# A change to a kernel

A Trainium2 kernel in Tile for eight cores. Each change is traced through the code before it is run; then its result is given, and at the end why.

## The inputs

From the reference program:

~~~python
kernel_name = 'mk_seq_postln_d1_jaxref_r4_318cc2'
_drawn_inputs = setup_float32
def setup_float32(seed: int=0):
    np.random.seed(seed)
    _w = jnp.asarray
    def _L0_attn_setup():
        import jax, jax.numpy as jnp
        import numpy as np
        key = jax.random.key(0)
        ks = jax.random.split(key, 5)
        B, S, D = (1, 1024, 512)
        H, Dh = (16, 128)
        scale = 1.0 / np.sqrt(D).astype(np.float32)
        return {'x': jax.random.normal(ks[0], (B, S, D), dtype=jnp.float32), 'W_K': jax.random.normal(ks[1], (H, Dh, D), dtype=jnp.float32) * scale, 'W_Q': jax.random.normal(ks[2], (H, Dh, D), dtype=jnp.float32) * scale, 'W_V': jax.random.normal(ks[3], (H, Dh, D), dtype=jnp.float32) * scale, 'W_O': jax.random.normal(ks[4], (D, H * Dh), dtype=jnp.float32) * scale}
    _L0_attn_in = _L0_attn_setup()
    def _L0_ffn_setup():
        import jax, jax.numpy as jnp
        import numpy as np
        B, T = (1, 128)
        DIM = 512
        MOE_INTER = 352
        N_EXPERTS = 64
        TOPK = 6
        N_SHARED = 2
        SHARED_INTER = N_SHARED * MOE_INTER
        CAPACITY = 128
        ROUTE_SCALE = 1.0
        key = jax.random.key(0)
        ks = jax.random.split(key, 8)
        def w(k, shape, fan_in):
            return jax.random.normal(k, shape, jnp.float32) * fan_in ** (-0.5)
        return {'x': jax.random.normal(ks[0], (B, T, DIM), jnp.float32), 'gate_w': w(ks[1], (N_EXPERTS, DIM), DIM), 'w1': w(ks[2], (N_EXPERTS, MOE_INTER, DIM), DIM), 'w2': w(ks[3], (N_EXPERTS, DIM, MOE_INTER), MOE_INTER), 'w3': w(ks[4], (N_EXPERTS, MOE_INTER, DIM), DIM), 'sw1': w(ks[5], (SHARED_INTER, DIM), DIM), 'sw2': w(ks[6], (DIM, SHARED_INTER), SHARED_INTER), 'sw3': w(ks[7], (SHARED_INTER, DIM), DIM)}
    _L0_ffn_in = _L0_ffn_setup()
    _d = {'L0_attn_x': _L0_attn_in['x'], 'L0_attn_W_K': _L0_attn_in['W_K'], 'L0_attn_W_Q': _L0_attn_in['W_Q'], 'L0_attn_W_V': _L0_attn_in['W_V'], 'L0_attn_W_O': _L0_attn_in['W_O'], 'L0_ffn_gate_w': _L0_ffn_in['gate_w'], 'L0_ffn_w1': _L0_ffn_in['w1'], 'L0_ffn_w2': _L0_ffn_in['w2'], 'L0_ffn_w3': _L0_ffn_in['w3'], 'L0_ffn_sw1': _L0_ffn_in['sw1'], 'L0_ffn_sw2': _L0_ffn_in['sw2'], 'L0_ffn_sw3': _L0_ffn_in['sw3']}
    _x0 = _d['L0_attn_x']
    _d['L0_attn_x'] = jax.random.normal(jax.random.fold_in(jax.random.key(0), 1), (1, 2048, 512), dtype=_x0.dtype)
    del _x0
    return _d
def setup_float32(seed=0):
    import zlib
    import numpy as np
    out = dict(_drawn_inputs(seed))
    spreads = {}
    factors = {}
    for name, (base, spread) in spreads.items():
        noise = np.random.default_rng([zlib.crc32(name.encode()), seed]).standard_normal(out[name].shape)
        drawn = base * np.exp(spread * noise) if base else spread * noise
        out[name] = jnp.asarray(drawn.astype(out[name].dtype))
    for name, factor in factors.items():
        out[name] = (out[name] * factor).astype(out[name].dtype)
    return out
def setup_inputs():
    return {k: jnp.asarray(v).astype(jnp.bfloat16) for k, v in setup_float32(0).items()}
~~~

## The kernel

This version passes the check below. Parts that the changes do not touch are left out, as marked.

~~~python
import concourse.bass as bass
import concourse.tile as tile
from concourse import mybir
from concourse.kernels.custom_comms.operand import get_peer_info
from concourse.libnrt import ArmIdentity, PhysicalAddress, logical_to_physical_core_id
AX = ("core_a", "core_b", "hbm")
BF = mybir.dt.bfloat16
F32 = mybir.dt.float32
I32 = mybir.dt.int32
U32 = mybir.dt.uint32
ACT = mybir.ActivationFunctionType
OP = mybir.AluOpType
AXX = mybir.AxisListType.X
ET = mybir.EngineType
SAFE_LO, SAFE_HI = 1e-20, 1e30
RG = [list(range(8))]
def input_shard_spec():
    return {
        "L0_attn_W_K": (AX, None, None),
        "L0_attn_W_Q": (AX, None, None),
        "L0_attn_W_V": (AX, None, None),
        "L0_attn_W_O": (None, AX),
# ... lines 23 to 28 left out
    }
def root_routes():
    routes, incs = {}, {}
    for k in range(128):
        arm = ArmIdentity(k, n=128)
        rank = arm.logical % 8
        root = logical_to_physical_core_id(arm.logical - rank)
        peer = get_peer_info(arm.pa, PhysicalAddress.from_phys(root))
        routes[k] = (rank, peer)
        if rank:
            incs[root] = incs.get(root, 0) + bin(peer.peer_dma_mask).count("1")
    return routes, incs
def kernel(tc, ins, outs):
    nc = tc.nc
# ... lines 43 to 45 left out
    WK, WQ, WV, WO = (ins["L0_attn_W_" + s] for s in "KQVO")
# ... lines 47 to 52 left out
    with ExitStack() as st:
        cst = st.enter_context(tc.tile_pool(name="cst", bufs=1))
        ps_b = st.enter_context(tc.tile_pool(name="ps_b", bufs=4, space=bass.MemoryType.PSUM))
        ps_z = st.enter_context(tc.tile_pool(name="ps_z", bufs=4, space=bass.MemoryType.PSUM))
        dr = st.enter_context(tc.tile_pool(name="dr", bufs=1, space=bass.MemoryType.DRAM))
        wk = st.enter_context(tc.tile_pool(name="wk", bufs=1))
        wn = st.enter_context(tc.tile_pool(name="wn", bufs=3))
        pp = st.enter_context(tc.tile_pool(name="pp", bufs=4))
        ident = cst.tile([128, 128], BF, name="ident")
        nc.gpsimd.memset(ident[:], 1.0)
        nc.gpsimd.affine_select(out=ident[:], in_=ident[:], compare_op=OP.is_equal, fill=0.0, base=0,
                                pattern=[[-1, 128]], channel_multiplier=1)
        evac_n = [0]
        def evac(o, i):
            evac_n[0] += 1
            if evac_n[0] % 2:
                nc.vector.tensor_copy(o, i)
            else:
                nc.scalar.copy(o, i)
        wq_ns = []
        for j, W in enumerate((WQ, WK, WV)):
            wq_ns.append(wn.tile([128, 2, 512], BF, name="wq_n%d" % j, tag="a1"))
            (nc.scalar if j % 2 == 0 else nc.sync).dma_start(out=wq_ns[j][:], in_=W.rearrange("h p d -> p h d"))
        x_sbs = [cst.tile([128, 8, 512], BF, name="x_sb%d" % i, tag="big%d" % i) for i in range(2)]
        for j in range(8):
            (nc.scalar if j % 2 else nc.sync).dma_start(out=x_sbs[j // 4][:, 2 * (j % 4):2 * (j % 4) + 2, :],
                              in_=x[256 * j:256 * (j + 1), :].rearrange("(t p) d -> p t d", p=128))
        wo_n = wn.tile([128, 4, 256], BF, name="wo_n", tag="a3")
        nc.scalar.dma_start(out=wo_n[:], in_=WO.rearrange("(a p) f -> p a f", p=128))
        s1_n = wn.tile([88, 2, 512], BF, name="s1_n", tag="a3")
        nc.scalar.dma_start(out=s1_n[:, 0, :], in_=SW1[:, :])
        nc.scalar.dma_start(out=s1_n[:, 1, :], in_=SW3[:, :])
        s2_n = wn.tile([128, 4, 88], BF, name="s2_n", tag="a2")
        nc.scalar.dma_start(out=s2_n[:], in_=SW2.rearrange("(a p) f -> p a f", p=128))
        gw_n = wn.tile([64, 512], BF, name="gw_n", tag="a2")
        nc.scalar.dma_start(out=gw_n[:], in_=GW[:, :])
        x_own = cst.tile([128, 2, 512], BF, name="x_own", tag="x_own")
        for c in range(2):
            nc.sync.dma_start(out=x_own[:, c, :], in_=x[bass.ds(pid * 128 + c * 1024, 128), :])
        Xd = dr.tile([2048, 512], BF, name="Xd")
        Pd = dr.tile([2176, 512], BF, name="Pd")
        triu = cst.tile([128, 128], BF, name="triu")
# ... lines 95 to 97 left out
        mhalf = cst.tile([128, 1], F32, name="mhalf")
        nc.gpsimd.memset(mhalf[:], -0.5)
        onef = cst.tile([128, 1], F32, name="onef")
        nc.gpsimd.memset(onef[:], 1.0)
        ones = cst.tile([128, 128], BF, name="ones")
        nc.gpsimd.memset(ones[:], 1.0)
        io16 = cst.tile([128, 16], F32, name="io16")
        nc.gpsimd.iota(io16[:], pattern=[[1, 16]], base=0, channel_multiplier=0, allow_small_or_imprecise_dtypes=True)
        tok2 = cst.tile([128, 2], F32, name="tok2")
        nc.gpsimd.iota(tok2[:], pattern=[[1, 2]], base=0, channel_multiplier=2, allow_small_or_imprecise_dtypes=True)
        qpos = cst.tile([128, 16], F32, name="qpos")
        nc.gpsimd.iota(qpos[:], pattern=[[128, 16]], base=0, channel_multiplier=1, allow_small_or_imprecise_dtypes=True)
        t256 = cst.tile([128, 8, 64], BF, name="t256")
        nc.gpsimd.iota(t256[:], pattern=[[256, 8], [0, 64]], base=0, channel_multiplier=0, allow_small_or_imprecise_dtypes=True)
        dump = cst.tile([128, 1], F32, name="dump")
        nc.gpsimd.iota(dump[:], pattern=[[0, 1]], base=2048, channel_multiplier=1, allow_small_or_imprecise_dtypes=True)
        bd = cst.tile([128, 8, 8], F32, name="bd")
# ... lines 115 to 119 left out
        hm = cst.tile([128, 16], F32, name="hm")
# ... lines 121 to 124 left out
        wT = cst.tile([128, 3, 4, 256], BF, name="wT")
        for j in range(3):
            t = ps_b.tile([128, 4, 256], BF, name="tr", tag="b")
            for h in range(2):
                for dk in range(4):
                    nc.tensor.transpose(t[:, dk, h * 128:(h + 1) * 128], wq_ns[j][:, h, dk * 128:(dk + 1) * 128], ident[:])
            evac(wT[:, j, :, :], t[:])
        xTs = [cst.tile([128, 4, 1024], BF, name="xT%d" % i, tag="big%d" % (2 + i)) for i in range(2)]
        def xpose(tt):
            t = ps_b.tile([128, 4, 256], BF, name="tr", tag="b")
            for a in range(2):
                for dk in range(4):
                    nc.tensor.transpose(t[:, dk, a * 128:(a + 1) * 128], x_sbs[tt // 4][:, 2 * (tt % 4) + a, dk * 128:(dk + 1) * 128], ident[:])
            evac(xTs[tt // 4][:, :, (tt % 4) * 256:(tt % 4 + 1) * 256], t[:])
        qT = cst.tile([128, 2, 2048], BF, name="qT", tag="big5")
        kT = cst.tile([128, 2, 2048], BF, name="kT", tag="big6")
        v1 = cst.tile([128, 16, 2, 129], BF, name="v1", tag="big7")
        nc.vector.memset(v1[:, :, :, 128:129], 1.0)
        def qkv(g):
            for j, dst in ((0, qT), (1, kT)):
                for h in range(2):
                    m = ps_b.tile([128, 512], F32, name="mm", tag="b")
                    for dk in range(4):
                        nc.tensor.matmul(m[:], lhsT=wT[:, j, dk, h * 128:(h + 1) * 128],
                                         rhs=xTs[g // 2][:, dk, (g % 2) * 512:(g % 2 + 1) * 512], start=dk == 0, stop=dk == 3)
                    evac(dst[:, h, g * 512:(g + 1) * 512], m[:])
            for tp in range(2):
                m = ps_b.tile([128, 2, 256], F32, name="mm", tag="b")
                for a in range(2):
                    t = g * 4 + tp * 2 + a
                    for dk in range(4):
                        nc.tensor.matmul(m[:, a, :], lhsT=xTs[t // 8][:, dk, (t % 8) * 128:(t % 8 + 1) * 128], rhs=wT[:, 2, dk, :],
                                         start=dk == 0, stop=dk == 3)
                t0 = g * 4 + tp * 2
                evac(v1[:, t0:t0 + 2, :, 0:128], m[:].rearrange("p a (h e) -> p a h e", h=2))
        SC = 1.0 / float(128.0) ** 0.5
        zTs = [cst.tile([128, 8, 2, 128], BF, name="zT%d" % c, tag="zT%d" % c) for c in range(2)]
        rsums = [cst.tile([128, 2, 8], F32, name="rsum%d" % c) for c in range(2)]
        flags = {}
        def guard_flag(c):
            ok = wk.tile([128, 2, 16], F32, name="ok")
            okc = wk.tile([128, 1], F32, name="okc")
            rs = rsums[c][:].rearrange("p h t -> p (h t)")
            nc.vector.tensor_scalar(ok[:, 0, :], rs, SAFE_LO, None, op0=OP.is_ge)
            nc.vector.scalar_tensor_tensor(ok[:, 1, :], rs, SAFE_HI, ok[:, 0, :], op0=OP.is_le, op1=OP.mult, accum_out=okc[:])
            m = ps_b.tile([128, 512], F32, name="mm", tag="b")
            nc.tensor.matmul(m[0:1, 0:1], lhsT=okc[:], rhs=onef[:], start=True, stop=True)
            flags[c] = cst.tile([1, 1], I32, name="cnt%d" % c)
            nc.vector.tensor_copy(flags[c][:], m[0:1, 0:1])
        def guard(c):
            v = nc.values_load(flags[c][:], min_val=0, max_val=2048)
            with tc.If(v < 2048):
                for h in range(2):
                    with tc.For_i(0, 8, 1) as qt:
                        safe_attn(c, h, qt)
        def safe_attn(c, h, qt):
            nch = 2 * c + 2
            mx = wk.tile([128, 4], F32, name="mx")
            nb = wk.tile([128, 1], F32, name="nb")
            thr = wk.tile([128, 1], F32, name="thr")
            nc.vector.tensor_copy(thr[:], qpos[:, bass.ds(qt + c * 8, 1)])
            rm = wk.tile([128, 2, 512], F32, name="rm", tag="zr")
            r, mk = rm[:, 0, :], rm[:, 1, :]
            def scores(j):
                s = ps_b.tile([128, 512], F32, name="s", tag="b")
                nc.tensor.matmul(s[:], lhsT=qT[:, h, bass.ds(qt * 128 + c * 1024, 128)], rhs=kT[:, h, j * 512:(j + 1) * 512],
                                 start=True, stop=True)
                nc.gpsimd.iota(mk, pattern=[[1, 512]], base=j * 512, channel_multiplier=0, allow_small_or_imprecise_dtypes=True)
                nc.vector.tensor_scalar(mk, mk, thr[:], -3e38, op0=OP.is_gt, op1=OP.mult)
                nc.vector.tensor_tensor(r, s[:], mk, op=OP.add)
# ... lines 195 to 198 left out
            z = ps_z.tile([128, 2, 256], F32, name="z", tag="z")
            for j in range(nch):
                scores(j)
                nc.vector.tensor_scalar(r, r, nb[:], None, op0=OP.subtract)
                P = pp.tile([128, 512], BF, name="P")
                nc.scalar.activation(P[:], r, ACT.Exp, scale=SC)
                t = ps_b.tile([128, 4, 128], BF, name="tr", tag="b")
                for a in range(4):
                    nc.tensor.transpose(t[:, a, :], P[:, a * 128:(a + 1) * 128], ident[:])
                PT = pp.tile([128, 512], BF, name="P")
                nc.vector.tensor_copy(PT[:], t[:].rearrange("p a q -> p (a q)"))
                for a in range(4):
                    k = 4 * j + a
                    nc.tensor.matmul(z[:, 0, 0:129], lhsT=PT[:, a * 128:(a + 1) * 128], rhs=v1[:, k, h, :],
                                     start=k == 0, stop=k == 4 * nch - 1)
            nc.vector.reciprocal(nb[:], z[:, 0, 128:129])
            zn = pp.tile([128, 512], BF, name="P")
            nc.vector.tensor_scalar(zn[:, 0:128], z[:, 0, 0:128], nb[:], None, op0=OP.mult)
            t = ps_b.tile([128, 4, 128], BF, name="tr", tag="b")
            nc.tensor.transpose(t[:, 0, :], zn[:, 0:128], ident[:])
            nc.vector.tensor_copy(zTs[c][:, bass.ds(qt, 1), h, :], t[:, 0:1, :])
        def attn(g, h):
            c = g // 2
            zz = [ps_z.tile([128, 2, 256], F32, name="z", tag="z") for _ in range(2)]
            kts = list(range(4 * g, 4 * g + 4)) + list(range(4 * g))
            for kt in kts:
                off = max(0, kt - 4 * g) * 128
                s = ps_b.tile([128, 512], F32, name="s", tag="b")
                nc.tensor.matmul(s[:, off:512], lhsT=kT[:, h, kt * 128:(kt + 1) * 128],
                                 rhs=qT[:, h, g * 512 + off:(g + 1) * 512], start=True, stop=True)
                P = pp.tile([128, 512], BF, name="P")
                nc.scalar.activation(P[:, off:512], s[:, off:512], ACT.Exp, scale=SC)
                if kt >= 4 * g:
                    nc.gpsimd.affine_select(out=P[:, off:off + 128], in_=P[:, off:off + 128], compare_op=OP.is_ge,
                                            fill=0.0, base=0, pattern=[[1, 128]], channel_multiplier=-1)
                for qt in range(off // 128, 4):
                    last = kts[-1] if g > 0 else 4 * g + qt
                    nc.tensor.matmul(zz[qt // 2][:, qt % 2, 0:129], lhsT=P[:, qt * 128:(qt + 1) * 128], rhs=v1[:, kt, h, :],
                                     start=kt == 4 * g and qt % 2 == 0, stop=kt == last, skip_group_check=True)
            zn = wk.tile([128, 4, 128], BF, name="zn", bufs=2)
            for i in range(2):
                rec = wk.tile([128, 2], F32, name="rec", bufs=2)
                rs = rsums[c][:, h, (g % 2) * 4 + 2 * i:(g % 2) * 4 + 2 * i + 2]
                nc.vector.tensor_copy(rs, zz[i][:, :, 128])
                nc.vector.reciprocal(rec[:], rs)
                nc.vector.tensor_tensor(zn[:, 2 * i:2 * i + 2, :], zz[i][:, :, 0:128],
                                        rec[:].unsqueeze(2).to_broadcast([128, 2, 128]), op=OP.mult)
            t = ps_b.tile([128, 4, 128], BF, name="tr", tag="b")
            for qt in range(4):
                nc.tensor.transpose(t[:, qt, :], zn[:, qt, :], ident[:])
            r0 = (g % 2) * 4
            nc.vector.tensor_copy(zTs[c][:, r0:r0 + 4, h, :], t[:])
        for tt in range(4):
            xpose(tt)
        for g in range(2):
            qkv(g)
        pk = cst.tile([128, 2240], BF, name="pk", tag="pk")
        nc.gpsimd.memset(pk[:, 1728:2240], 0.0)
        for a2 in range(1):
            t = ps_b.tile([128, 2, 512], BF, name="tr", tag="b")
            for h in range(2):
                for a in range(4):
                    nc.tensor.transpose(t[:, h, a * 128:(a + 1) * 128], wo_n[:, a, h * 128:(h + 1) * 128], ident[:])
            evac(pk[:, 0:1024].rearrange("p (h d) -> p h d", h=2), t[:])
            t = ps_b.tile([128, 2, 4, 88], BF, name="tr", tag="b")
            for w in range(2):
                for dk in range(4):
                    nc.tensor.transpose(t[:, w, dk, :], s1_n[:, w, dk * 128:(dk + 1) * 128], ident[0:88, 0:88])
            evac(pk[:, 1024:1728].rearrange("p (w k i) -> p w k i", w=2, k=4), t[:])
            t = ps_b.tile([128, 512], BF, name="tr", tag="b")
            for a in range(4):
                nc.tensor.transpose(t[0:88, a * 128:(a + 1) * 128], s2_n[:, a, :], ident[:])
            evac(pk[0:88, 1728:2240], t[0:88, :])
        wpk = cst.tile([128, 8, 2240], BF, name="wpk", tag="wpk")
        with tc.collective(replica_groups=RG, shared_outs=[wpk[:]], sems=1, stream="w") as cc:
            inc = cc.remote_dma_broadcast_einops(wpk[:], pk[:], remote_sem=cc.sems[0], repeat="R p f -> S p R f")
            cc.wait_inc(cc.sems[0], inc, acquire=[wpk[:]])
        gwT = cst.tile([128, 4, 64], BF, name="gwT")
        t = ps_b.tile([128, 4, 64], BF, name="tr", tag="b")
        for dk in range(4):
            nc.tensor.transpose(t[:, dk, :], gw_n[:, dk * 128:(dk + 1) * 128], ident[0:64, 0:64])
        evac(gwT[:], t[:])
        x1 = cst.tile([128, 2, 512], F32, name="x1", tag="pk")
        x1T = cst.tile([128, 4, 2, 128], BF, name="x1T")
        ABs = []
        Ms = []
        def layernorm(dst, src, tag):
            stt = wk.tile([128, 6], F32, name="st")
            nc.vector.bn_stats(stt[:], src)
            mv = wk.tile([128, 2], F32, name="mv")
            nc.vector.bn_aggr(mv[:], stt[:])
            rs = wk.tile([128, 1], F32, name="rs")
            nc.vector.tensor_scalar(rs[:], mv[:, 1:2], 1e-5, None, op0=OP.add)
            nc.gpsimd.tensor_tensor(rs[:], rs[:], mhalf[:], op=OP.pow)
            nc.vector.tensor_scalar(dst, src, mv[:, 0:1], rs[:], op0=OP.subtract, op1=OP.mult)
        zrs = {}
        def send_z(c):
            zr = zrs[c] = wk.tile([128, 8, 2, 128], BF, name="zr")
            with tc.collective(replica_groups=RG, shared_outs=[zr[:]], sems=1, stream="z%d" % c) as cc:
                inc = cc.remote_dma_broadcast_einops(
                    zr[:].rearrange("p r h t -> p r (h t)"), zTs[c][:].rearrange("p s h t -> p s (h t)"),
                    remote_sem=cc.sems[0], rearrange="R p S f -> S p R f")
                cc.wait_inc(cc.sems[0], inc, acquire=[zr[:]])
        xbs = {}
        def oproj(c):
            zr = zrs[c]
            m = ps_b.tile([128, 512], F32, name="mm", tag="b")
            for s in range(8):
                for h in range(2):
                    nc.tensor.matmul(m[:], lhsT=zr[:, s, h, :], rhs=wpk[:, s, h * 512:(h + 1) * 512],
                                     start=s == 0 and h == 0, stop=s == 7 and h == 1)
            r = wk.tile([128, 512], F32, name="res")
            nc.vector.tensor_tensor(r[:], m[:], x_own[:, c, :], op=OP.add)
            layernorm(x1[:, c, :], r[:], "a%d" % c)
            xb = xbs[c] = wk.tile([128, 512], BF, name="xb")
            nc.vector.tensor_copy(xb[:], x1[:, c, :])
            with tc.collective(replica_groups=RG, shared_outs=[Xd[:]], sems=1, stream="x%d" % c) as cc:
                inc = cc.remote_dma_broadcast_einops(
                    Xd[:].rearrange("(r p c) f -> p r c f", p=128, c=2)[:, :, c, :], xb[:],
                    remote_sem=cc.sems[0], repeat="R p f -> S p R f", exact_deps=True)
                cc.wait_inc(cc.sems[0], inc, acquire=[Xd[:]])
        Ges = {}
        def router(c):
            xb = xbs[c]
            t = ps_b.tile([128, 4, 128], BF, name="tr", tag="b")
            for dk in range(4):
                nc.tensor.transpose(t[:, dk, :], xb[:, dk * 128:(dk + 1) * 128], ident[:])
            nc.scalar.copy(x1T[:, :, c, :], t[:])
            m = ps_b.tile([128, 512], F32, name="mm", tag="b")
            for dk in range(4):
                nc.tensor.matmul(m[:, 0:64], lhsT=x1T[:, dk, c, :], rhs=gwT[:, dk, :], start=dk == 0, stop=dk == 3)
            lg = wk.tile([128, 64], F32, name="lg")
            nc.vector.tensor_copy(lg[:], m[:, 0:64])
            t8 = wk.tile([128, 8], F32, name="t8")
            nc.vector.max(t8[:], lg[:])
            nm = wk.tile([128, 1], F32, name="nm")
            nc.vector.tensor_scalar(nm[:], t8[:, 0:1], -1.0, None, op0=OP.mult)
            ex = wk.tile([128, 64], F32, name="ex")
            sm = wk.tile([128, 1], F32, name="sm")
            nc.scalar.activation(ex[:], lg[:], ACT.Exp, bias=nm[:], accum_out=sm[:])
            rc = wk.tile([128, 1], F32, name="rc")
            nc.vector.reciprocal(rc[:], sm[:])
            nc.vector.tensor_scalar(ex[:], ex[:], rc[:], 1e-30, op0=OP.mult, op1=OP.max)
            G = wk.tile([128, 64], BF, name="G")
            nc.vector.scalar_tensor_tensor(G[:], lg[:], t8[:, 5:6], ex[:], op0=OP.is_ge, op1=OP.mult)
            m = ps_b.tile([128, 512], BF, name="tr", tag="b")
            nc.tensor.transpose(m[0:64, 0:128], G[:], ident[:])
            GT = wk.tile([64, 128], BF, name="GT")
            nc.vector.tensor_copy(GT[:], m[0:64, 0:128])
            Ge = Ges[c] = wk.tile([8, 8, 128], BF, name="Ge")
            with tc.collective(replica_groups=RG, shared_outs=[Ge[:]], sems=1, stream="g%d" % c) as cc:
                inc = cc.remote_dma_broadcast_einops(Ge[:], GT[:], remote_sem=cc.sems[0],
                                                     rearrange="R (S e) t -> S e R t")
                cc.wait_inc(cc.sems[0], inc, acquire=[Ge[:]])
        def slots(c):
            Ge = Ges[c]
            m = ps_b.tile([128, 512], BF, name="tr", tag="b")
            for T in range(8):
                nc.tensor.transpose(m[:, T * 8:(T + 1) * 8], Ge[:, T, :], ident[0:8, 0:8])
            M = cst.tile([128, 64], BF, name="M%d" % c)
            nc.vector.tensor_scalar(M[:], m[:, 0:64], 0.0, None, op0=OP.is_gt)
            Gt = wk.tile([128, 64], F32, name="Gt")
            nc.scalar.copy(Gt[:], m[:, 0:64])
            Ms.append(M)
            m = ps_b.tile([128, 512], F32, name="mm", tag="b")
            first = True
            if c == 1:
                for T in range(8):
                    nc.tensor.matmul(m[:, 0:64], lhsT=ones[:], start=first, stop=False, skip_group_check=True,
                                     rhs=Ms[0][:, T * 8:(T + 1) * 8].unsqueeze(1).to_broadcast([128, 8, 8]))
                    first = False
            nc.tensor.matmul(m[:, 0:64], lhsT=triu[:], rhs=M[:], start=first, stop=False, skip_group_check=True)
            for T in range(7):
                k = 7 - T
                nc.tensor.matmul(m[:, (T + 1) * 8:64], lhsT=ones[:], start=False, stop=T == 6, skip_group_check=True,
                                 rhs=M[:, T * 8:(T + 1) * 8].unsqueeze(1).to_broadcast([128, k, 8]))
            pf = wk.tile([128, 64], F32, name="pf")
            nc.vector.tensor_scalar(pf[:], M[:], -4096.0, 4095.0, op0=OP.mult, op1=OP.add)
            pi = wk.tile([128, 64], I32, name="pi")
            nc.vector.tensor_tensor(pi[:], pf[:], m[:, 0:64], op=OP.add)
            hi = wk.tile([128, 64], I32, name="hi")
            lo = wk.tile([128, 64], I32, name="lo")
            nc.vector.tensor_scalar(lo[:], pi[:], 7, None, op0=OP.bitwise_and)
            nc.vector.tensor_scalar(hi[:], pi[:], 3, None, op0=OP.arith_shift_right)
            B = wk.tile([128, 8, 4, 64], BF, name="B%d" % c, bufs=1)
            B0 = B[:, :, 0, :].rearrange("p t (e l) -> p t e l", e=8)
            nc.vector.tensor_tensor(B0, lo[:].rearrange("p (t e) -> p t e", t=8).unsqueeze(3).to_broadcast([128, 8, 8, 8]),
                                    io16[:, 0:8].unsqueeze(1).unsqueeze(1).to_broadcast([128, 8, 8, 8]), op=OP.is_equal)
            A = wk.tile([128, 64, 16], BF, name="A%d" % c, bufs=1)
            nc.vector.tensor_tensor(A[:], hi[:].unsqueeze(2).to_broadcast([128, 64, 16]),
                                    io16[:].unsqueeze(1).to_broadcast([128, 64, 16]), op=OP.is_equal)
            nc.vector.tensor_scalar(B[:, :, 1, :], B[:, :, 0, :], tok2[:, c:c + 1], None, op0=OP.mult)
            nc.vector.tensor_tensor(B[:, :, 2, :], B[:, :, 0, :], t256[:], op=OP.mult)
            nc.vector.tensor_tensor(B[:, :, 3, :].rearrange("p t (e l) -> p t e l", e=8), B0,
                                    Gt[:].rearrange("p (t e) -> p t e", t=8).unsqueeze(3).to_broadcast([128, 8, 8, 8]), op=OP.mult)
            ABs.append((A, B))
        zero = wk.tile([128, 512], BF, name="xg", bufs=8)
        nc.gpsimd.memset(zero[:], 0.0)
        nc.sync.dma_start(out=Pd[:].rearrange("(a p) f -> p a f", p=128),
                          in_=zero[:].unsqueeze(1).to_broadcast([128, 17, 512]))
        w13T, w2T = {}, {}
        def wexp(e):
            a1 = wn.tile([128, 2, 2, 512], BF, name="a1")
            a3 = wn.tile([96, 2, 512], BF, name="a3")
            a2 = wn.tile([128, 4, 352], BF, name="a2")
            for w, W in enumerate((W1, W3)):
                nc.sync.dma_start(out=a1[:, w, :, :], in_=W[e, 0:256, :].rearrange("(a p) d -> p a d", p=128))
                nc.sync.dma_start(out=a3[:, w, :], in_=W[e, 256:352, :])
            nc.sync.dma_start(out=a2[:], in_=W2[e].rearrange("(a p) i -> p a i", p=128))
            tE = cst.tile([128, 4352], BF, name="wE%d" % e, tag="big%d" % e)
            t13 = tE[:, 0:2816].rearrange("p (w k i) -> p w k i", w=2, k=4)
            t2 = tE[:, 2816:4352].rearrange("p (c d) -> p c d", c=3)
            for w in range(2):
                t = ps_b.tile([128, 4, 256], BF, name="tr", tag="b")
                for a in range(2):
                    for dk in range(4):
                        nc.tensor.transpose(t[:, dk, a * 128:(a + 1) * 128], a1[:, w, a, dk * 128:(dk + 1) * 128], ident[:])
                evac(t13[:, w, :, 0:256], t[:])
            t = ps_b.tile([128, 2, 4, 96], BF, name="tr", tag="b")
            for w in range(2):
                for dk in range(4):
                    nc.tensor.transpose(t[:, w, dk, :], a3[:, w, dk * 128:(dk + 1) * 128], ident[0:96, 0:96])
            evac(t13[:, :, :, 256:352], t[:])
            t = ps_b.tile([128, 2, 512], BF, name="tr", tag="b")
            for ic in range(2):
                for a in range(4):
                    nc.tensor.transpose(t[:, ic, a * 128:(a + 1) * 128], a2[:, a, ic * 128:(ic + 1) * 128], ident[:])
            evac(t2[:, 0:2, :], t[:])
            t = ps_b.tile([128, 512], BF, name="tr", tag="b")
            for a in range(4):
                nc.tensor.transpose(t[0:96, a * 128:(a + 1) * 128], a2[:, a, 256:352], ident[:])
            evac(t2[0:96, 2, :], t[0:96, :])
            w13T[e] = t13
            w2T[e] = t2
        base = cst.tile([128, 2, 512], F32, name="base", tag="zT1")
        hs = cst.tile([88, 8, 256], BF, name="hs", tag="zT0")
        def shared_h(s):
            m1 = ps_b.tile([128, 512], F32, name="mm", tag="b")
            for w in range(2):
                for dk in range(4):
                    o = 1024 + w * 352 + dk * 88
                    nc.tensor.matmul(m1[0:88, w * 256:(w + 1) * 256], lhsT=wpk[:, s, o:o + 88],
                                     rhs=x1T[:, dk, :, :].rearrange("p c t -> p (c t)"), start=dk == 0, stop=dk == 3)
            sg = wk.tile([88, 256], F32, name="sg", bufs=2)
            nc.scalar.activation(sg[:], m1[0:88, 0:256], ACT.Silu)
            nc.vector.tensor_tensor(hs[:, s, :], sg[:], m1[0:88, 256:512], op=OP.mult)
        for h in range(2):
            for g in range(2):
                attn(g, h)
        guard_flag(0)
        for tt in range(4, 8):
            xpose(tt)
        qkv(2)
        guard(0)
        send_z(0)
        qkv(3)
        oproj(0)
        attn(2, 0)
        router(0)
        attn(2, 1)
        slots(0)
        attn(3, 0)
        attn(3, 1)
        guard_flag(1)
        guard(1)
        send_z(1)
        wexp(0)
        wexp(1)
        wexp(2)
        oproj(1)
        wexp(3)
        router(1)
        wexp(4)
        slots(1)
        for i in range(4):
            shared_h(i)
        m = ps_b.tile([128, 512], F32, name="mm", tag="b")
        n = 0
        for c in range(2):
            A, B = ABs[c]
# ... lines 479 to 482 left out
        Dm = wk.tile([128, 4, 8, 8], F32, name="Dm", bufs=1)
        nc.vector.tensor_tensor(Dm[:], m[:, 0:256].rearrange("p (v e l) -> p v e l", v=4, e=8),
                                bd[:].unsqueeze(1).to_broadcast([128, 4, 8, 8]), op=OP.mult)
        D = wk.tile([128, 4, 8], F32, name="D", bufs=1)
        nc.vector.tensor_reduce(D[:], Dm[:].rearrange("p v e l -> p v l e"), axis=AXX, op=OP.add)
        L = wk.tile([128, 4, 16, 8], F32, name="L", bufs=1, tag="res")
        nc.vector.tensor_tensor(L[:], D[:].unsqueeze(2).to_broadcast([128, 4, 16, 8]),
                                hm[:].unsqueeze(1).unsqueeze(3).to_broadcast([128, 4, 16, 8]), op=OP.mult)
        m = ps_b.tile([128, 512], F32, name="mm", tag="b")
# ... lines 492 to 494 left out
        S = cst.tile([128, 4, 8], F32, name="S")
        nc.vector.tensor_copy(S[:].rearrange("p v e -> p (v e)"), m[:, 0:32])
        idf = wk.tile([128, 8], F32, name="idf")
        nc.vector.tensor_tensor(idf[:], S[:, 1, :], S[:, 2, :], op=OP.add)
        idg = cst.tile([128, 8], U32, name="idg")
        nc.vector.tensor_copy(idg[:], idf[:])
        nv = wk.tile([128, 8], F32, name="nv")
        nc.vector.tensor_scalar(nv[:], S[:, 0, :], -1.0, 1.0, op0=OP.mult, op1=OP.add)
        ids = cst.tile([128, 8], U32, name="ids")
        nc.vector.scalar_tensor_tensor(ids[:], nv[:], dump[:], idf[:], op0=OP.mult, op1=OP.add)
        xgs = []
        for e in range(8):
            xg = wk.tile([128, 512], BF, name="xg", bufs=8)
            nc.gpsimd.indirect_dma_start(out=xg[:], out_offset=None, in_=Xd[:],
                                         in_offset=bass.IndirectOffsetOnAxis(ap=idg[:, e:e + 1], axis=0))
            xgs.append(xg)
        for i in range(4, 8):
            shared_h(i)
        for c in range(2):
            m = ps_b.tile([128, 512], F32, name="mm", tag="b")
            for s in range(8):
                nc.tensor.matmul(m[:], lhsT=hs[:, s, c * 128:(c + 1) * 128], rhs=wpk[0:88, s, 1728:2240],
                                 start=s == 0, stop=s == 7)
            nc.vector.tensor_tensor(base[:, c, :], m[:], x1[:, c, :], op=OP.add)
        xes, hhs = {}, {}
        def exp_in(e):
            t = ps_b.tile([128, 4, 128], BF, name="tr", tag="b")
            for dk in range(4):
                nc.tensor.transpose(t[:, dk, :], xgs[e][:, dk * 128:(dk + 1) * 128], ident[:])
            xes[e] = wk.tile([128, 4, 128], BF, name="xe", bufs=3)
            nc.vector.tensor_copy(xes[e][:], t[:])
        def exp_up(e):
            hh = [ps_z.tile([128, 3, 128], F32, name="hh", tag="z") for _ in range(2)]
            for w in range(2):
                for ic in range(3):
                    n = 128 if ic < 2 else 96
                    for dk in range(4):
                        nc.tensor.matmul(hh[w][0:n, ic, :], lhsT=w13T[e][:, w, dk, ic * 128:ic * 128 + n], rhs=xes[e][:, dk, :],
                                         start=dk == 0, stop=dk == 3)
            sg = wk.tile([128, 3, 128], F32, name="sge", bufs=2)
            hT = wk.tile([128, 3, 128], BF, name="hT", bufs=2)
            for (a, b, n) in ((0, 2, 128), (2, 3, 96)):
                nc.scalar.activation(sg[0:n, a:b, :], hh[0][0:n, a:b, :], ACT.Silu)
                nc.vector.tensor_tensor(hT[0:n, a:b, :], sg[0:n, a:b, :], hh[1][0:n, a:b, :], op=OP.mult)
            hhs[e] = hT
        def exp_down(e):
            m = ps_b.tile([128, 512], F32, name="mm", tag="b")
            for ic in range(3):
                n = 128 if ic < 2 else 96
                nc.tensor.matmul(m[:], lhsT=hhs[e][0:n, ic, :], rhs=w2T[e][0:n, ic, :], start=ic == 0, stop=ic == 2)
            y = wk.tile([128, 512], BF, name="y", bufs=3)
            nc.scalar.mul(y[:], m[:], S[:, 3, e:e + 1])
            nc.gpsimd.indirect_dma_start(out=Pd[:], out_offset=bass.IndirectOffsetOnAxis(ap=ids[:, e:e + 1], axis=0),
                                         in_=y[:], in_offset=None, compute_op=OP.add)
        with tc.manual_schedule(engines={ET.PE}):
            exp_in(0)
            exp_in(1)
            exp_up(0)
            for e in range(8):
                if e + 5 < 8:
                    wexp(e + 5)
# ... lines 556 to 560 left out
        pro = cst.tile([128, 9, 1024], BF, name="pro", tag="wpk")
        pr, oe = pro[:, 8, :], pro[:, 0:8, :]
        ob = cst.tile([128, 1024], BF, name="ob", tag="x_own")
        Pv = Pd[0:2048, :].rearrange("(s h p c) f -> h s p (c f)", s=8, h=2, c=2)
        with tc.collective(replica_groups=RG, shared_outs=[pr], shared_ins=[Pd[0:2048, :]], sems=2, stream="p") as cc:
            for hf in range(2):
                pp_ = pr[64 * hf:64 * hf + 64, :]
                inc = cc.remote_dma_broadcast_einops(pp_, Pv[hf], remote_sem=cc.sems[hf], reduce="R S p f -> S p f", op=OP.add)
                cc.wait_inc(cc.sems[hf], inc, acquire=[pp_], acquire_for_writing=[Pd[0:2048, :]])
        with tc.collective(replica_groups=RG, shared_outs=[oe], sems=2, stream="o") as cc:
            for hf in range(2):
                P = slice(64 * hf, 64 * hf + 64)
                rr = wk.tile([128, 2, 512], F32, name="rr", tag="zr")
                st2 = wk.tile([128, 2, 6], F32, name="st2", bufs=2)
                mv2 = wk.tile([128, 2, 2], F32, name="mv2", bufs=2)
                rs2 = wk.tile([128, 2], F32, name="rs2", bufs=2)
                nb2 = wk.tile([128, 2], F32, name="nb2", bufs=2)
# ... lines 578 to 600 left out
~~~

## The check

Each version is built for the chip and then run in the instruction-level simulator with its race detector on. The run must end, and the outputs must be finite and agree with the reference within bounds. A version can fail by a data race, a semaphore race, a deadlock, NaN or inf, wrong values, a read of memory that it has not written, or a refusal by the build. The simulator fills memory that was never written with NaN and refuses most reads of bytes that still belong to an earlier tile. Tile gives a tile its slot at its first write; tiles of one tag take their slots in the order in which the code first writes them, while other ready work may be reordered; a deadlock over slots is found when the kernel is built. The race detector takes semaphore waits and drains, with what follows from them, as order. Queue order serves between TensorE's matmuls and transposes, except in the row-tile case below; on another engine it does not order a compute instruction's write after an earlier compute instruction's read, whatever the distance. It also counts as data races, when nothing orders them, two engines on one PSUM bank and 32-partition quadrant, reads included; two matmuls from different row tiles of one tiling mode into one bank and quadrant; and two Pool instructions in which different Q7 cores both read or both write the same 16 partitions, the cores being counted from each operand's start partition. A wait on an engine's compute instruction covers its earlier compute instructions. Most reads of SBUF or PSUM bytes last written under another tensor's name are refused, padding included.

## Change 1, to the kernel above

~~~diff
--- before.py
+++ after.py
@@ -52,12 +52,12 @@
     from contextlib import ExitStack
     with ExitStack() as st:
         cst = st.enter_context(tc.tile_pool(name="cst", bufs=1))
-        ps_b = st.enter_context(tc.tile_pool(name="ps_b", bufs=4, space=bass.MemoryType.PSUM))
-        ps_z = st.enter_context(tc.tile_pool(name="ps_z", bufs=4, space=bass.MemoryType.PSUM))
+        ps_b = st.enter_context(tc.tile_pool(name="ps_b", bufs=5, space=bass.MemoryType.PSUM))
+        ps_z = st.enter_context(tc.tile_pool(name="ps_z", bufs=3, space=bass.MemoryType.PSUM))
         dr = st.enter_context(tc.tile_pool(name="dr", bufs=1, space=bass.MemoryType.DRAM))
         wk = st.enter_context(tc.tile_pool(name="wk", bufs=1))
         wn = st.enter_context(tc.tile_pool(name="wn", bufs=3))
-        pp = st.enter_context(tc.tile_pool(name="pp", bufs=4))
+        pp = st.enter_context(tc.tile_pool(name="pp", bufs=5))
         ident = cst.tile([128, 128], BF, name="ident")
         nc.gpsimd.memset(ident[:], 1.0)
         nc.gpsimd.affine_select(out=ident[:], in_=ident[:], compare_op=OP.is_equal, fill=0.0, base=0,
@@ -140,15 +140,15 @@
         kT = cst.tile([128, 2, 2048], BF, name="kT", tag="big6")
         v1 = cst.tile([128, 16, 2, 129], BF, name="v1", tag="big7")
         nc.vector.memset(v1[:, :, :, 128:129], 1.0)
-        def qkv(g):
-            for j, dst in ((0, qT), (1, kT)):
-                for h in range(2):
-                    m = ps_b.tile([128, 512], F32, name="mm", tag="b")
-                    for dk in range(4):
-                        nc.tensor.matmul(m[:], lhsT=wT[:, j, dk, h * 128:(h + 1) * 128],
-                                         rhs=xTs[g // 2][:, dk, (g % 2) * 512:(g % 2 + 1) * 512], start=dk == 0, stop=dk == 3)
-                    evac(dst[:, h, g * 512:(g + 1) * 512], m[:])
-            for tp in range(2):
+        def qkv_units(g, dve_only=False):
+            ev = nc.vector.tensor_copy if dve_only else evac
+            def qk(j, dst, h):
+                m = ps_b.tile([128, 512], F32, name="mm", tag="b")
+                for dk in range(4):
+                    nc.tensor.matmul(m[:], lhsT=wT[:, j, dk, h * 128:(h + 1) * 128],
+                                     rhs=xTs[g // 2][:, dk, (g % 2) * 512:(g % 2 + 1) * 512], start=dk == 0, stop=dk == 3)
+                ev(dst[:, h, g * 512:(g + 1) * 512], m[:])
+            def vv(tp):
                 m = ps_b.tile([128, 2, 256], F32, name="mm", tag="b")
                 for a in range(2):
                     t = g * 4 + tp * 2 + a
@@ -156,7 +156,9 @@
                         nc.tensor.matmul(m[:, a, :], lhsT=xTs[t // 8][:, dk, (t % 8) * 128:(t % 8 + 1) * 128], rhs=wT[:, 2, dk, :],
                                          start=dk == 0, stop=dk == 3)
                 t0 = g * 4 + tp * 2
-                evac(v1[:, t0:t0 + 2, :, 0:128], m[:].rearrange("p a (h e) -> p a h e", h=2))
+                ev(v1[:, t0:t0 + 2, :, 0:128], m[:].rearrange("p a (h e) -> p a h e", h=2))
+            return [lambda j=j, dst=dst, h=h: qk(j, dst, h) for h in range(2) for j, dst in ((0, qT), (1, kT))] + \
+                [lambda tp=tp: vv(tp) for tp in range(2)]
         SC = 1.0 / float(128.0) ** 0.5
         zTs = [cst.tile([128, 8, 2, 128], BF, name="zT%d" % c, tag="zT%d" % c) for c in range(2)]
         rsums = [cst.tile([128, 2, 8], F32, name="rsum%d" % c) for c in range(2)]
@@ -217,41 +219,63 @@
             t = ps_b.tile([128, 4, 128], BF, name="tr", tag="b")
             nc.tensor.transpose(t[:, 0, :], zn[:, 0:128], ident[:])
             nc.vector.tensor_copy(zTs[c][:, bass.ds(qt, 1), h, :], t[:, 0:1, :])
-        def attn(g, h):
-            c = g // 2
-            zz = [ps_z.tile([128, 2, 256], F32, name="z", tag="z") for _ in range(2)]
-            kts = list(range(4 * g, 4 * g + 4)) + list(range(4 * g))
-            for kt in kts:
+        def attention(groups, fillers, lead=2):
+            tiles = []
+            for g, h in groups:
+                kts = list(range(4 * g, 4 * g + 4)) + list(range(4 * g))
+                tiles += [(g, h, kt, kts) for kt in kts]
+            Ps, zzs, late = {}, {}, {}
+            def score(i):
+                g, h, kt, kts = tiles[i]
                 off = max(0, kt - 4 * g) * 128
                 s = ps_b.tile([128, 512], F32, name="s", tag="b")
                 nc.tensor.matmul(s[:, off:512], lhsT=kT[:, h, kt * 128:(kt + 1) * 128],
                                  rhs=qT[:, h, g * 512 + off:(g + 1) * 512], start=True, stop=True)
-                P = pp.tile([128, 512], BF, name="P")
+                P = Ps[i] = pp.tile([128, 512], BF, name="P")
                 nc.scalar.activation(P[:, off:512], s[:, off:512], ACT.Exp, scale=SC)
                 if kt >= 4 * g:
                     nc.gpsimd.affine_select(out=P[:, off:off + 128], in_=P[:, off:off + 128], compare_op=OP.is_ge,
                                             fill=0.0, base=0, pattern=[[1, 128]], channel_multiplier=-1)
-                for qt in range(off // 128, 4):
+            def pv(i):
+                g, h, kt, kts = tiles[i]
+                if kt == kts[0]:
+                    zzs[g, h] = [ps_z.tile([128, 2, 256], F32, name="z", tag="z") for _ in range(2)]
+                zz, P = zzs[g, h], Ps.pop(i)
+                for qt in range(max(0, kt - 4 * g), 4):
                     last = kts[-1] if g > 0 else 4 * g + qt
                     nc.tensor.matmul(zz[qt // 2][:, qt % 2, 0:129], lhsT=P[:, qt * 128:(qt + 1) * 128], rhs=v1[:, kt, h, :],
                                      start=kt == 4 * g and qt % 2 == 0, stop=kt == last, skip_group_check=True)
-            zn = wk.tile([128, 4, 128], BF, name="zn", bufs=2)
-            for i in range(2):
-                rec = wk.tile([128, 2], F32, name="rec", bufs=2)
-                rs = rsums[c][:, h, (g % 2) * 4 + 2 * i:(g % 2) * 4 + 2 * i + 2]
-                nc.vector.tensor_copy(rs, zz[i][:, :, 128])
-                nc.vector.reciprocal(rec[:], rs)
-                nc.vector.tensor_tensor(zn[:, 2 * i:2 * i + 2, :], zz[i][:, :, 0:128],
-                                        rec[:].unsqueeze(2).to_broadcast([128, 2, 128]), op=OP.mult)
-            t = ps_b.tile([128, 4, 128], BF, name="tr", tag="b")
-            for qt in range(4):
-                nc.tensor.transpose(t[:, qt, :], zn[:, qt, :], ident[:])
-            r0 = (g % 2) * 4
-            nc.vector.tensor_copy(zTs[c][:, r0:r0 + 4, h, :], t[:])
-        for tt in range(4):
-            xpose(tt)
+                if kt == kts[-1]:
+                    c = g // 2
+                    zn = wk.tile([128, 4, 128], BF, name="zn", bufs=2)
+                    for a in range(2):
+                        rec = wk.tile([128, 2], F32, name="rec", bufs=2)
+                        rs = rsums[c][:, h, (g % 2) * 4 + 2 * a:(g % 2) * 4 + 2 * a + 2]
+                        nc.vector.tensor_copy(rs, zz[a][:, :, 128])
+                        nc.vector.reciprocal(rec[:], rs)
+                        nc.vector.tensor_tensor(zn[:, 2 * a:2 * a + 2, :], zz[a][:, :, 0:128],
+                                                rec[:].unsqueeze(2).to_broadcast([128, 2, 128]), op=OP.mult)
+                    def flip():
+                        t = ps_b.tile([128, 4, 128], BF, name="tr", tag="b")
+                        for qt in range(4):
+                            nc.tensor.transpose(t[:, qt, :], zn[:, qt, :], ident[:])
+                        r0 = (g % 2) * 4
+                        nc.vector.tensor_copy(zTs[c][:, r0:r0 + 4, h, :], t[:])
+                    late[min(i + 2, len(tiles) - 1)] = flip
+            for i in range(-lead, len(tiles)):
+                if i + lead < len(tiles):
+                    score(i + lead)
+                if i >= 0:
+                    pv(i)
+                    for f in fillers.get(i, ()):
+                        f()
+                    if i in late:
+                        late.pop(i)()
         for g in range(2):
-            qkv(g)
+            xpose(2 * g)
+            xpose(2 * g + 1)
+            for u in qkv_units(g):
+                u()
         pk = cst.tile([128, 2240], BF, name="pk", tag="pk")
         nc.gpsimd.memset(pk[:, 1728:2240], 0.0)
         for a2 in range(1):
@@ -397,7 +421,8 @@
         nc.sync.dma_start(out=Pd[:].rearrange("(a p) f -> p a f", p=128),
                           in_=zero[:].unsqueeze(1).to_broadcast([128, 17, 512]))
         w13T, w2T = {}, {}
-        def wexp(e):
+        def wexp_units(e, dve_only=False):
+            ev = nc.vector.tensor_copy if dve_only else evac
             a1 = wn.tile([128, 2, 2, 512], BF, name="a1")
             a3 = wn.tile([96, 2, 512], BF, name="a3")
             a2 = wn.tile([128, 4, 352], BF, name="a2")
@@ -405,73 +430,95 @@
                 nc.sync.dma_start(out=a1[:, w, :, :], in_=W[e, 0:256, :].rearrange("(a p) d -> p a d", p=128))
                 nc.sync.dma_start(out=a3[:, w, :], in_=W[e, 256:352, :])
             nc.sync.dma_start(out=a2[:], in_=W2[e].rearrange("(a p) i -> p a i", p=128))
-            tE = cst.tile([128, 4352], BF, name="wE%d" % e, tag="big%d" % e)
-            t13 = tE[:, 0:2816].rearrange("p (w k i) -> p w k i", w=2, k=4)
-            t2 = tE[:, 2816:4352].rearrange("p (c d) -> p c d", c=3)
-            for w in range(2):
+            tE = {}
+            def views():
+                if not tE:
+                    w = cst.tile([128, 4352], BF, name="wE%d" % e, tag="big%d" % e)
+                    tE[0] = w13T[e] = w[:, 0:2816].rearrange("p (w k i) -> p w k i", w=2, k=4)
+                    tE[1] = w2T[e] = w[:, 2816:4352].rearrange("p (c d) -> p c d", c=3)
+                return tE[0], tE[1]
+            def up(w):
                 t = ps_b.tile([128, 4, 256], BF, name="tr", tag="b")
                 for a in range(2):
                     for dk in range(4):
                         nc.tensor.transpose(t[:, dk, a * 128:(a + 1) * 128], a1[:, w, a, dk * 128:(dk + 1) * 128], ident[:])
-                evac(t13[:, w, :, 0:256], t[:])
-            t = ps_b.tile([128, 2, 4, 96], BF, name="tr", tag="b")
-            for w in range(2):
-                for dk in range(4):
-                    nc.tensor.transpose(t[:, w, dk, :], a3[:, w, dk * 128:(dk + 1) * 128], ident[0:96, 0:96])
-            evac(t13[:, :, :, 256:352], t[:])
-            t = ps_b.tile([128, 2, 512], BF, name="tr", tag="b")
-            for ic in range(2):
+                ev(views()[0][:, w, :, 0:256], t[:])
+            def up_rest():
+                t = ps_b.tile([128, 2, 4, 96], BF, name="tr", tag="b")
+                for w in range(2):
+                    for dk in range(4):
+                        nc.tensor.transpose(t[:, w, dk, :], a3[:, w, dk * 128:(dk + 1) * 128], ident[0:96, 0:96])
+                ev(views()[0][:, :, :, 256:352], t[:])
+            def down():
+                t = ps_b.tile([128, 2, 512], BF, name="tr", tag="b")
+                for ic in range(2):
+                    for a in range(4):
+                        nc.tensor.transpose(t[:, ic, a * 128:(a + 1) * 128], a2[:, a, ic * 128:(ic + 1) * 128], ident[:])
+                ev(views()[1][:, 0:2, :], t[:])
+            def down_rest():
+                t = ps_b.tile([128, 512], BF, name="tr", tag="b")
                 for a in range(4):
-                    nc.tensor.transpose(t[:, ic, a * 128:(a + 1) * 128], a2[:, a, ic * 128:(ic + 1) * 128], ident[:])
-            evac(t2[:, 0:2, :], t[:])
-            t = ps_b.tile([128, 512], BF, name="tr", tag="b")
-            for a in range(4):
-                nc.tensor.transpose(t[0:96, a * 128:(a + 1) * 128], a2[:, a, 256:352], ident[:])
-            evac(t2[0:96, 2, :], t[0:96, :])
-            w13T[e] = t13
-            w2T[e] = t2
+                    nc.tensor.transpose(t[0:96, a * 128:(a + 1) * 128], a2[:, a, 256:352], ident[:])
+                ev(views()[1][0:96, 2, :], t[0:96, :])
+            return [lambda: up(0), lambda: up(1), up_rest, down, down_rest]
+        def wexp(e):
+            for u in wexp_units(e):
+                u()
         base = cst.tile([128, 2, 512], F32, name="base", tag="zT1")
         hs = cst.tile([88, 8, 256], BF, name="hs", tag="zT0")
-        def shared_h(s):
-            m1 = ps_b.tile([128, 512], F32, name="mm", tag="b")
-            for w in range(2):
-                for dk in range(4):
-                    o = 1024 + w * 352 + dk * 88
-                    nc.tensor.matmul(m1[0:88, w * 256:(w + 1) * 256], lhsT=wpk[:, s, o:o + 88],
-                                     rhs=x1T[:, dk, :, :].rearrange("p c t -> p (c t)"), start=dk == 0, stop=dk == 3)
-            sg = wk.tile([88, 256], F32, name="sg", bufs=2)
-            nc.scalar.activation(sg[:], m1[0:88, 0:256], ACT.Silu)
-            nc.vector.tensor_tensor(hs[:, s, :], sg[:], m1[0:88, 256:512], op=OP.mult)
-        for h in range(2):
-            for g in range(2):
-                attn(g, h)
-        guard_flag(0)
-        for tt in range(4, 8):
-            xpose(tt)
-        qkv(2)
+        def shared_h(c, s2):
+            m1 = ps_b.tile([128, 2, 2, 128], F32, name="mm", tag="b")
+            for a in range(2):
+                for w in range(2):
+                    for dk in range(4):
+                        o = 1024 + w * 352 + dk * 88
+                        nc.tensor.matmul(m1[0:88, w, a, :], lhsT=wpk[:, 2 * s2 + a, o:o + 88], rhs=x1T[:, dk, c, :],
+                                         start=dk == 0, stop=dk == 3)
+            sg = wk.tile([88, 2, 128], F32, name="sg", bufs=2)
+            nc.scalar.activation(sg[:], m1[0:88, 0, :, :], ACT.Silu)
+            nc.vector.tensor_tensor(hs[:, 2 * s2:2 * s2 + 2, c * 128:(c + 1) * 128], sg[:], m1[0:88, 1, :, :], op=OP.mult)
+        def shared_out(c):
+            m = ps_b.tile([128, 512], F32, name="mm", tag="b")
+            for s in range(8):
+                nc.tensor.matmul(m[:], lhsT=hs[:, s, c * 128:(c + 1) * 128], rhs=wpk[0:88, s, 1728:2240],
+                                 start=s == 0, stop=s == 7)
+            nc.vector.tensor_tensor(base[:, c, :], m[:], x1[:, c, :], op=OP.add)
+        manual = {"engines": {ET.PE}}
+        fill = {}
+        units = [lambda tt=tt: xpose(tt) for tt in (4, 5)] + qkv_units(2, True) + [lambda tt=tt: xpose(tt) for tt in (6, 7)] + \
+            qkv_units(3, True)
+        for n, u in enumerate(units):
+            fill.setdefault(n + 2 + n // 2, []).append(u)
+        with tc.manual_schedule(**manual):
+            attention([(0, 0), (0, 1), (1, 0), (1, 1)], fill)
+            guard_flag(0)
         guard(0)
         send_z(0)
-        qkv(3)
-        oproj(0)
-        attn(2, 0)
-        router(0)
-        attn(2, 1)
-        slots(0)
-        attn(3, 0)
-        attn(3, 1)
-        guard_flag(1)
+        fill = {}
+        for e in range(4):
+            for n, u in enumerate(wexp_units(e, True)):
+                fill.setdefault((1, 16, 36, 46)[e] + 2 * n, []).append(u)
+        fill[26] = [lambda: oproj(0)]
+        fill.setdefault(44, []).append(lambda: router(0))
+        fill.setdefault(54, []).append(lambda: slots(0))
+        with tc.manual_schedule(**manual):
+            attention([(2, 0), (2, 1), (3, 0), (3, 1)], fill)
+            guard_flag(1)
         guard(1)
         send_z(1)
-        wexp(0)
-        wexp(1)
-        wexp(2)
-        oproj(1)
-        wexp(3)
-        router(1)
-        wexp(4)
-        slots(1)
-        for i in range(4):
-            shared_h(i)
+        with tc.manual_schedule(**manual):
+            for e in range(4, 8):
+                wexp(e)
+            oproj(1)
+            for i in range(4):
+                shared_h(0, i)
+            router(1)
+            shared_out(0)
+            for i in range(2):
+                shared_h(1, i)
+            slots(1)
+            for i in range(2, 4):
+                shared_h(1, i)
         m = ps_b.tile([128, 512], F32, name="mm", tag="b")
         n = 0
         for c in range(2):
@@ -508,14 +555,7 @@
             nc.gpsimd.indirect_dma_start(out=xg[:], out_offset=None, in_=Xd[:],
                                          in_offset=bass.IndirectOffsetOnAxis(ap=idg[:, e:e + 1], axis=0))
             xgs.append(xg)
-        for i in range(4, 8):
-            shared_h(i)
-        for c in range(2):
-            m = ps_b.tile([128, 512], F32, name="mm", tag="b")
-            for s in range(8):
-                nc.tensor.matmul(m[:], lhsT=hs[:, s, c * 128:(c + 1) * 128], rhs=wpk[0:88, s, 1728:2240],
-                                 start=s == 0, stop=s == 7)
-            nc.vector.tensor_tensor(base[:, c, :], m[:], x1[:, c, :], op=OP.add)
+        shared_out(1)
         xes, hhs = {}, {}
         def exp_in(e):
             t = ps_b.tile([128, 4, 128], BF, name="tr", tag="b")
@@ -551,8 +591,6 @@
             exp_in(1)
             exp_up(0)
             for e in range(8):
-                if e + 5 < 8:
-                    wexp(e + 5)
                 if e + 2 < 8:
                     exp_in(e + 2)
                 if e + 1 < 8:
~~~

### Trace

1. The diff, in order.
 - Pools: `ps_b` 4 to 5, `ps_z` 4 to 3, `pp` 4 to 5.
 - `qkv(g)` becomes `qkv_units(g, dve_only)`, a list of closures writing `qT`, `kT`, `v1`.
 - `attn` becomes `attention(groups, fillers, lead=2)`: scores run two tiles ahead, fillers are keyed by tile index, and the transposes into `zTs` run late through `flip`.
 - Setup: `xpose` and the units of groups 0 and 1 interleave.
 - `wexp` becomes `wexp_units`: five closures, with `a1`, `a3`, `a2` loaded when the list is built and `wE%d` made lazily by `views()`.
 - `shared_h(c, s2)` works per half and per pair of sources; `shared_out(c)` is split off.
 - Main sequence: `fill` dictionaries, `manual_schedule` on PE, all eight experts prepared before dispatch.
 - The later `shared_h`, base loop and in-loop `wexp` are removed.

2. Pools. PSUM: 5 + 3 = 8 banks. The largest `ps_b` tiles, such as `[128, 4, 256]` BF, are 2048 bytes, one bank; `z` as `[128, 2, 256]` F32 is 2048 bytes too. The Trainium skill's PSUM page gives 8 banks of 2 KiB per partition, so they fit exactly. `pp` grows by 512 * 2 = 1024 bytes per partition. Growth is small and the total cannot be formed from the printed lines.

3. Can three `z` slots jam the PE order? Group A takes slots 0 and 1, group B slots 2 and 0. B's second tile is first written only after A's `zz[0]` is released. A's releases come from the vector copies, reciprocals and multiplies traced at A's last `pv`, and these need A's matmuls, already earlier on PE, and from the third group on a `zn` slot, freed by a `flip` earlier on PE. `hh` in `exp_up` behaves likewise: its earlier readers are the Silu and multiply of the previous expert. No cycle.

4. Can `P` run out? At loop index i, `score(i + 2)` is traced before `pv(i)`, so P tiles i, i+1, i+2 are live; five slots hold them. `score(i + 2)` waits at worst on `pv(i - 3)`, which lies before it on PE.

5. First attention, tile count. Groups are (0,0), (0,1), (1,0), (1,1). For g=0, `kts` is `range(0, 4)` plus `range(0)`: 4 tiles. For g=1 it is `range(4, 8)` plus `range(4)`: 8 tiles. Total 4 + 4 + 8 + 8 = 24, indices 0 to 23. The loop `for i in range(-lead, len(tiles))` visits -2 to 23, and `for f in fillers.get(i, ())` runs only at those indices.

6. First attention, filler count. `units` holds xpose 4, 5 (2), `qkv_units(2, True)` (4 + 2 = 6), xpose 6, 7 (2), `qkv_units(3, True)` (6): 16, n from 0 to 15. The key is `n + 2 + n // 2`. n=0 gives 2; n=1 gives 3; n=8 gives 14; n=14 gives 14 + 2 + 7 = 23; n=15 gives 15 + 2 + 7 = 24. Is key 24 ever called? The last i is 23. No drain of leftover keys follows the loop, and afterwards `fill = {}` discards the dictionary. Unit 15 is never called.

7. What unit 15 is. `qkv_units` returns four `qk` closures, then `vv(0)`, `vv(1)`. Unit 15 is therefore `vv(1)` of g=3: t0 = 3 * 4 + 2 = 14, and its write would be `ev(v1[:, t0:t0 + 2, :, 0:128], ...)`, key tiles 14 and 15 in both heads. Does another line write them? `v1` is otherwise written by `nc.vector.memset(v1[:, :, :, 128:129], 1.0)`, which covers column 128 alone, and by the units for t0 = 0 to 12. `v1` is the first tile printed under tag `big7`, so nothing earlier sits there. Columns 0 to 127 of tiles 14 and 15 are never written.

8. Who reads them. In the second attention, group (3, 0) has `kts` 12, 13, 14, 15, then 0 to 11. `pv` issues `rhs=v1[:, kt, h, :]` with kt=14 for qt 2 and 3, and kt=15 for qt 3. These reads are unconditional on every core. The rhs carries 128 unwritten columns and one column of ones. The simulator's fill there is NaN.

9. Could the guard mask it? `rsums` is copied from `zz[a][:, :, 128]`, the column of ones, so sums stay finite and `guard_flag(1)` sees nothing odd from these bytes. The safe path would also read `v1[:, k, h, :]` up to k=15 when c=1. No line replaces the data. NaN in z would go through `zn`, `zTs[1]`, `send_z(1)` and `oproj(1)` into the later values, but the read comes first.

10. Remaining places: second attention. Tiles: 12 + 12 + 16 + 16 = 56, indices 0 to 55. Expert keys run 1 to 9, 16 to 24, 36 to 44, 46 to 54; `oproj(0)` sits at 26, `router(0)` at 44, `slots(0)` at 54. All lie below 56, and `fill[26] =` overwrites no expert key. Nothing is dropped here.

11. Weight loads. `a1` has three slots and four experts are loaded before the attention. Expert 3's DMA waits for expert 0's `up(0)` and `up(1)`, at keys 1 and 3. Those need expert 0's DMA, issued earlier on the sync queue, and nothing on PE before them needs expert 3. It can proceed.

12. The `big` tags. `wE0` replaces `x_sb0` (last read by xpose 3), `wE1` replaces `x_sb1` (xpose 7, key 15), `wE2` and `wE3` replace the xT tiles, whose surviving readers are all in the first attention. `wE5` to `wE7` replace `qT`, `kT`, `v1` only after `guard(1)`. A wE tile is 8704 bytes against 8192 for `x_sb`; a slot takes the largest of its tag.

13. `flip`. The first groups end at indices 3, 7 and 15 with flips at 5, 9 and 17; the last ends at 23, and `min(25, 23)` makes it run at 23, because `late` is tested after `pv`. `guard(0)` and `send_z(0)` find `zTs[0]` complete.

14. Shared experts. `shared_h(0, 0..3)` fills all eight sources of `hs` for c=0 before `shared_out(0)`; both halves of c=1 come before `shared_out(1)`. In `m1` the groups finish one after another, so a later start clearing written bits in the bank spoils no open group. `base` and `hs` take the zT slots after `send_z(1)`, and their DVE writes land in SBUF from one PSUM input each plus SBUF. Safe_attn and other lines are partly left out and do not bear on the finding.

15. Weighing. One fault is found, certain on every schedule: the last filler has key 24 in a 24-tile loop, so `v1` tiles 14 and 15 stay unwritten and group (3, 0) reads them. It should show at that matmul as a read of never-written memory; NaN downstream is the other possible report of the same fault, and comes after the read. The forecast is a failure by that read.

Verdict before the run: it reads memory that it has not written, or goes out of bounds (chance of passing: 3 in 100).

### Result

The version read memory that it had not written, or went out of bounds.

~~~text
concourse.bass_interp.WorkerFailure: Worker process crashed during simulation: 1 (exit code 1), 2 (exit code 1), 3 (exit code 1), 4 (exit code 1), 5 (exit code 1), 6 (exit code 1), 7 (exit code 1), 8 (exit code 1)
Worker 1 raised RuntimeError: Attempt to read data for sbuf tensor v1_238 (id: 33) accessed memory that's partially uninitialized
(The other workers' errors are in this exception's `raised`, and on stderr.)
~~~

## Trying a fix

Steps 6 to 8 found it: `v1_238` is `v1`, "partially uninitialized" because column 128 holds its memset ones while `vv(1)` of g=3 sat at key 24 of a 24-tile loop. Every filler key must stay at or below 23; the second `fill` already stays below 56.

~~~diff
--- before.py
+++ after.py
@@ -489,5 +489,5 @@
             qkv_units(3, True)
         for n, u in enumerate(units):
-            fill.setdefault(n + 2 + n // 2, []).append(u)
+            fill.setdefault(min(n + 2 + n // 2, 23), []).append(u)
         with tc.manual_schedule(**manual):
             attention([(0, 0), (0, 1), (1, 0), (1, 1)], fill)
~~~

Only n=15 changes key, from 24 to 23, behind n=14 in the same list, so all 16 units run and `v1` tiles 14 and 15 are written before group (3, 0). No tile grows. Index 23 takes one more `ps_b` slot, whose evacuation waits on nothing later, and `flip` follows it. The remaining risk is a fault in the second attention or later that the early crash hid; its keys, tags and orders recount clean. Chance of passing: 85 in 100.

The patched version passed the check.

The pass confirms that filling key tiles 14 and 15 of `v1` before the second attention is enough in the simulator; the patched version was not run on a chip. It is a cure: all 16 units run. It gives up the spacing of the last two fillers, which now both follow `pv(23)`. The `fillers.get(i, ())` loop still drops, without a message, any key past its last index, so a check there is another place to mend.

## Why change 1 failed

What decides the case is the rule of the check, borne out by the message: most reads of memory that the version has not written are refused, this one of `v1` among them. Before the change, `qkv(3)` was a direct call traced ahead of `attn(3, 0)`, so no loop bound could drop its last part. That the refused instruction is the matmul at kt=14 in group (3, 0) is likely; the message does not print it. A chip would be harmed too (not run): two of sixteen key tiles would be whatever SBUF held, and the guard reads only the sums from the ones column.

The trace in hindsight. The forecast was right. Step 6 decided it with key 24 against last index 23; step 7 identified the lost unit and step 8 its reader. Step 12 is right that `wE0` and `wE1` replace the `x_sb` tiles, by the tags `big0` and `big1`. It is false in "whose surviving readers are all in the first attention": the first xT tile, which `wE2` replaces, is read only by groups 0 and 1 in the setup, since `xTs[g // 2]` picks it for g = 0 and 1. Those reads come earlier still, so its conclusion holds. Steps 3, 4 and 11, on slots, are supported as far as the build goes: the simulation started. The patched version settles the other doubts for the simulator.

To carry over. When work is moved into a table keyed by loop index, compute every key, the smallest and the largest above all, and compare them with the indices at which the consuming loop runs the table's entries, then ask who else writes the bytes of any entry left over.
